# A change to a kernel

A Trainium2 kernel in Tile for eight cores. Each change is traced through the code before it is run; then its result is given, and at the end why.

## The inputs

From the reference program:

~~~python
kernel_name = 'mk_prb_d2_jaxref_r8_e7b4b1'
~~~

The reference program's inputs, by name, type and shape, before any split over the cores:

~~~text
L0_attn_x: bfloat16 [4, 1024, 128]
L0_attn_ln1_w: bfloat16 [128]
L0_attn_ln1_b: bfloat16 [128]
L0_attn_Wqk: bfloat16 [32, 128]
L0_attn_bqk: bfloat16 [32]
L0_attn_Wv: bfloat16 [256, 128]
L0_attn_bv: bfloat16 [256]
L0_attn_Wg: bfloat16 [256, 128]
L0_attn_bg: bfloat16 [256]
L0_attn_Wo: bfloat16 [128, 256]
L0_attn_bo: bfloat16 [128]
L0_attn_ln2_w: bfloat16 [128]
L0_attn_ln2_b: bfloat16 [128]
L0_attn_gamma: bfloat16 [4, 32]
L0_attn_beta: bfloat16 [4, 32]
L0_attn_pos_emb: bfloat16 [65]
L0_ffn_centroids: bfloat16 [64, 128]
L0_ffn_expert_biases: bfloat16 [64]
L0_ffn_Ws_up: bfloat16 [128, 64]
L0_ffn_Ws_down: bfloat16 [64, 128]
L0_ffn_W_up: bfloat16 [64, 128, 64]
L0_ffn_W_down: bfloat16 [64, 64, 128]
L1_attn_Wv: bfloat16 [128, 128]
L1_attn_bv: bfloat16 [128]
L1_attn_Wo: bfloat16 [128, 128]
L1_attn_bo: bfloat16 [128]
L1_ffn_gate_w: bfloat16 [8, 128]
L1_ffn_gate_b: bfloat16 [8]
L1_ffn_w0: bfloat16 [8, 256, 128]
L1_ffn_b0: bfloat16 [8, 256]
L1_ffn_w1: bfloat16 [8, 256, 128]
L1_ffn_b1: bfloat16 [8, 256]
L1_ffn_w2: bfloat16 [8, 128, 256]
L1_ffn_b2: bfloat16 [8, 128]
~~~

## The kernel

This version passes the check below. Parts that the changes do not touch are left out, as marked.

~~~python
from contextlib import ExitStack
import numpy as np
import ml_dtypes
from concourse import mybir, bass
from concourse.libnrt import PhysicalAddress, get_dma_mask_from_physical, logical_to_physical_core_id
BF = mybir.dt.bfloat16
HF = mybir.dt.float16
F32 = mybir.dt.float32
ACT = mybir.ActivationFunctionType
ALU = mybir.AluOpType
AX = mybir.AxisListType
EPS = 1e-5
# ... lines 13 to 26 left out
def _consts():
    c = np.zeros((128, 128 * 3 + 127), np.float32)
    c[:, 0:128] = np.eye(128)
    for m in range(128):
        h, d = divmod(m, 32)
# ... lines 32 to 37 left out
def _rope():
    pos = np.arange(1024, dtype=np.float32)
    inv = (np.float32(10000.0) ** (-np.arange(16, dtype=np.float32) / np.float32(16.0))).astype(np.float32)
    ang = (pos[:, None] * inv[None, :]).astype(np.float32)
    sin, cos = np.sin(ang), np.cos(ang)
    t = np.zeros((2, 128, 2, 512), np.float32)
    for half in range(2):
        for r in range(128):
# ... lines 46 to 51 stand in the diff
    phys = logical_to_physical_core_id(base + rank, arm.node_id_4, trn_type="TRN2")
    return phys, PhysicalAddress.from_phys(phys), get_dma_mask_from_physical(arm.pa.phys, phys)
def kernel(tc, ins, outs):
    nc = tc.nc
    V, S, T, P = nc.vector, nc.scalar, nc.tensor, nc.gpsimd
    sp = nc.sync
    out = outs[0]
    cst_d = nc.inline_tensor(_consts(), name="cst_tab")
    rope_d = nc.inline_tensor(_rope(), name="rope_tab")
    H2 = range(2)
    EN = mybir.EngineType
    with tc.sbuf_pool(name="per", bufs=1) as per, tc.psum_pool(name="ps", bufs=2) as ps, ExitStack() as st0, ExitStack() as st1, ExitStack() as st2:
        l0 = st0.enter_context(tc.sbuf_pool(name="l0", bufs=1))
        pools = {"wk": l0, "sb": l0}
        def big(name, shape=(128, 2, 512), dt=F32):
            return ps.tile(list(shape), dt, name=name, tag="big", bufs=2)
        def tp32(name):
            return ps.tile([128, 512], F32, name=name, tag="tp", bufs=2)
        def tpbf(name, shape, dt=BF):
            return ps.tile(shape, dt, name=name, tag="tp", bufs=2)
        def acc(name, shape=(128, 512)):
            return ps.tile(list(shape), F32, name=name, tag="acc", bufs=2)
        def keep(name, shape, dt=BF, bufs=1):
            return per.tile(list(shape), dt, name=name, bufs=bufs)
        def sb(name, shape, dt=BF):
            return pools["sb"].tile(list(shape), dt, name=name)
        def wkt(shape, dt, name, bufs=2):
            return pools["wk"].tile(list(shape), dt, name=name, bufs=bufs)
        def after(inst, earlier):
            tc.add_manual_dep(inst.ins, earlier.ins.name, mybir.DependencyInfo(mybir.DependencyClass.NoSync, mybir.DependencyReason.DATA), reason="order")
        ev = keep("ev", [128, 8, 512])
        evw = ev[:].rearrange("p a b -> p (a b)").bitcast(mybir.dt.uint32)
        kvr = keep("kvr", [64, 256], HF)
        xall = keep("xall", [128, 2, 512])
        wup = sb("wup", [128, 64, 64])
        wdn = sb("wdn", [128, 32, 128])
        wl1 = [keep("wl1%d" % k, [128, 8, 2, 128]) for k in range(3)]
        w0T, w1T, w2T = wl1
# ... lines 90 to 142 stand in the diff
            ld["gwn"] = sb("gwn", [8, 128])
            sp.dma_start(out=ld["gwn"][:], in_=ins["L1_ffn_gate_w"][:, :])
            ld["b01n"] = sb("b01n", [32, 128])
            sp.dma_start(out=ld["b01n"][0:16, :], in_=ins["L1_ffn_b0"][:, :].rearrange("e (c p) -> (e c) p", c=2))
            sp.dma_start(out=ld["b01n"][16:32, :], in_=ins["L1_ffn_b1"][:, :].rearrange("e (c p) -> (e c) p", c=2))
            ld["wv1n"] = sb("wv1n", [64, 128])
            sp.dma_start(out=ld["wv1n"][:], in_=ins["L1_attn_Wv"][:, :])
            ld["b2n"] = keep("b2n", [8, 128])
            sp.dma_start(out=ld["b2n"][:], in_=ins["L1_ffn_b2"][:, :])
            ld["bvb"] = keep("bvb", [128, 64])
            sp.dma_start(out=ld["bvb"][:], in_=ins["L1_attn_bv"][:].unsqueeze(0).to_broadcast([128, 64]))
            sp.dma_start(out=rows[:, 416:480], in_=ins["L1_attn_bv"][:].unsqueeze(0))
            sp.dma_start(out=rows[:, 480:608], in_=ins["L1_attn_bo"][:].unsqueeze(0))
# ... lines 156 to 171 stand in the diff
        def transp(dst, src):
            T.transpose(dst, src, (idh[:] if src.dtype == HF else ident)[0:src.shape[0], 0:src.shape[0]])
        def ln_stats(src3, name, n=4):
            st = keep("st_" + name, [128, n, 6], F32)
            mv = keep("mv_" + name, [128, n, 2], F32)
            for t in range(n):
                V.bn_stats(st[:, t, :], src3[:, t, :])
            for t in range(n):
                V.bn_aggr(mv[:, t, :], st[:, t, :])
            return mv
        def rstd_of(mv, name, n=4):
            ve = keep("ve_" + name, [128, n], F32)
            V.tensor_scalar(ve[:], mv[:, :, 1], 1.0, EPS, ALU.mult, ALU.add)
            rs = keep("rs_" + name, [128, n], F32)
            P.tensor_tensor(rs[:], ve[:], mhalf[:, 0:n], ALU.pow)
            return rs
        mv0 = ln_stats(x_sb, "l0", 4)
        rs0 = rstd_of(mv0, "l0", n=4)
        ve0b = sb("ve0b", [128, 4], F32)
        V.tensor_scalar(ve0b[:], mv0[:, :, 1], 1.0 + EPS, EPS * EPS, ALU.mult, ALU.add)
        rs0b = sb("rs0b", [128, 4], F32)
        P.tensor_tensor(rs0b[:], ve0b[:], mhalf[:, 0:4], ALU.pow)
        n_up = spread(wup[:].rearrange("p (r e) f -> p r (e f)", r=8), wupm[:].rearrange("p e f -> p (e f)"), 3)
        idf = keep("idf", [128, 128], F32)
# ... lines 196 to 209 stand in the diff
        pts = [acc("pt_xn0"), acc("pt_xn1")]
# ... lines 211 to 244 stand in the diff
        msk, wsel, wsum, wrec = r2([128, 2, 64], F32, "msk"), r2([128, 2, 64], F32, "wsel"), r2([128, 2], F32, "wsum"), r2([128, 2], F32, "wrec")
        cw, cwT = r2([128, 2, 64], HF, "cw"), r2([64, 256], HF, "cwT")
        vcol = sb("vcol", [128, 6], F32)
# ... lines 248 to 259 stand in the diff
        for t in H2:
            for h in H2:
# ... lines 262 to 271 stand in the diff
            V.tensor_scalar(wsum[h][:], wsum[h][:], 2e-8, None, ALU.add)
        for h in H2:
# ... lines 274 to 409 stand in the diff
                for c in range(2):
# ... lines 411 to 429 stand in the diff
        xbT32 = keep("xbT32", [128, 512], F32)
        gbc = [keep("gbc%d" % h, [128, 8, 256]) for h in H2]
        wgT8 = keep("wgT8", [8, 512])
        wg_d = [nc.dram_tensor("wg_d%d" % h, [8, 256], BF) for h in H2]
        bcol = keep("bcol", [128, 32], F32)
        gwT = keep("gwT", [128, 8], F32)
# ... lines 436 to 439 left out
        wop = keep("wop", [128, 16, 4, 32])
        woT1 = keep("woT1", [128, 16, 128])
        vaug = keep("vaug", [128, 8, 8, 32])
        wm = [sb("wm%d" % k, [128, 2, 128]) for k in range(3)]
        n_w = {}
        def w_prep(k):
# ... lines 446 to 452 stand in the diff
        def l1_small(ld):
            pw = tpbf("pw2", [128, 8, 128])
            transp(pw[:, 0, 0:32], ld["b01n"][:])
            transp(pw[:, 1, 0:8], ld["gwn"][:])
            transp(pw[:, 2, 0:64], ld["wv1n"][:])
            V.tensor_copy(bcol[:], pw[:, 0, 0:32])
            V.tensor_copy(gwT[:], pw[:, 1, 0:8])
            V.tensor_copy(wvT1[:], pw[:, 2, 0:64])
        def l1_pool(ld):
            P.memset(bvp[:], 0.0)
            P.tensor_copy(bvp[:, :, 0:8], rows[:, 416:480].rearrange("p (h j) -> p h j", j=8))
            P.memset(wvp[:], 0.0)
            P.tensor_copy(wvp[:, :, 0:8], wvT1[:].rearrange("p (h j) -> p h j", j=8))
            P.memset(vaug[:].rearrange("p a b c -> p (a b c)").bitcast(mybir.dt.uint32), 0)
            P.memset(vaug[:, :, :, 8:9], 1.0)
        def l1_pool2(ld):
            P.memset(wop[:].rearrange("p a b c -> p (a b c)").bitcast(mybir.dt.uint32), 0)
            P.tensor_copy(wop[:, :, :, 0:8], ld["wo1n"][:].rearrange("p (q j) -> p q j", j=8).unsqueeze(2).to_broadcast([128, 16, 4, 8]))
        def l1_bias():
            pbv = tp32("pbv")
            for s in H2:
                T.matmul(pbv[:, s:s + 1], bvp[:, 4 * s:4 * s + 4, :].rearrange("p a b -> p (a b)"), ones[:, 0:1], start=True, stop=True)
            V.tensor_copy(bvc[:], pbv[:, 0:2])
        def wo_prep(hlf):
            pw = tpbf("pw3", [128, 8, 128])
            for j in range(8):
# ... lines 479 to 485 stand in the diff
            mv1, rs1 = st["mv1"], st["rs1"]
            pt = tp32("pt_xb")
            for t in H2:
                V.tensor_scalar(xb32[:, 2 * h + t, :], x1[:, 2 * h + t, :], mv1[:, t, 0:1], rs1[:, t:t + 1], ALU.subtract, ALU.mult)
                T.transpose(pt[:, 128 * t:128 * t + 128], xb32[:, 2 * h + t, :], idf[:])
            S.copy(xbT[:, 256 * h:256 * h + 256], pt[:, 0:256])
            V.tensor_copy(xbT32[:, 256 * h:256 * h + 256], pt[:, 0:256])
        def l1_router(h, gb1):
            lgp = tp32("lgp")
            lgv = lgp[:, 0:16].rearrange("p (t e) -> p t e", e=8)
            for t in H2:
                T.matmul(lgv[:, t, :], xbT32[:, 256 * h + 128 * t:256 * h + 128 * t + 128], gwT[:], start=True, stop=True)
            lg = keep("lg%d" % h, [128, 2, 8], F32)
            V.tensor_tensor(lg[:], lgv, gb1[:].unsqueeze(1).to_broadcast([128, 2, 8]), ALU.add)
            srt = keep("srt%d" % h, [128, 2, 8], F32)
            for t in H2:
                V.max(srt[:, t, :], lg[:, t, :])
            df = keep("df%d" % h, [128, 2, 1], F32)
            V.tensor_tensor(df[:], srt[:, :, 0:1], srt[:, :, 1:2], ALU.subtract)
# ... lines 505 to 516 left out
            pt = tpbf("pt_wg", [8, 256])
# ... lines 518 to 523 left out
        def f_up(n):
            h, q = divmod(n, 4)
            xs = xbT[:, 256 * h:256 * h + 256]
            ph1 = big("ph1", (128, 4, 256))
            g1s[n] = keep("g1", [128, 4, 256], bufs=6)
            for j in range(4):
                T.matmul(ph1[:, j, :], w1T[:, 2 * q + j // 2, j % 2, :], xs, start=True, stop=True)
            for j in range(4):
                st["silu"] = S.activation(g1s[n][:, j, :], ph1[:, j, :], ACT.Silu, bias=bcol[:, 16 + 4 * q + j:17 + 4 * q + j])
        def f_gate(n):
            h, q = divmod(n, 4)
            g2s[n] = keep("g2", [128, 4, 256], bufs=3)
            eng = V if n in (0, 3, 6) else P
# ... lines 537 to 548 left out
        def f_init():
            y1 = acc("y1", (128, 4, 128))
            for t in range(4):
                T.matmul(y1[:, t, :], ones[:, 0:128], rows[:, 480:608], start=(t == 0), stop=False, skip_group_check=True)
            st["y1"] = y1
        def f_bias(h):
            for t in H2:
                T.matmul(st["y1"][:, 2 * h + t, :], wgT8[:, 256 * h + 128 * t:256 * h + 128 * t + 128], b2n[:], start=False, stop=False, skip_group_check=True)
        def f_down(n):
            h, q = divmod(n, 4)
            for j in range(4):
                for t in range(2):
                    T.matmul(st["y1"][:, 2 * h + t, :], ats[n][:, j, 128 * t:128 * t + 128], w2T[:, 2 * q + j // 2, j % 2, :],
                             start=False, stop=(q == 3 and j == 3), skip_group_check=True)
        pT = keep("pT", [128, 2, 2, 512])
        def heads(s, hf, eng):
            pp = tp32("pp")
            T.matmul(pp[:], wvp[:, 4 * s:4 * s + 4, :].rearrange("p a b -> p (a b)"), xall[:, hf, :], start=True, stop=True)
            if eng is S:
                S.activation(pT[:, s, hf, :], pp[:], ACT.Identity, bias=bvc[:, s:s + 1])
            else:
                V.tensor_scalar(pT[:, s, hf, :], pp[:], bvc[:, s:s + 1], None, ALU.add)
        def values(hf):
            pvt = tp32("pvt")
            pv4 = pvt[:, 0:256].rearrange("p (k n) -> p k n", k=4)
            for t in range(4):
# ... lines 575 to 634 stand in the diff
        w_wait(2)
        l1_norm_b(1)
        for arm in tc.SwitchCoreId([EN.Pool], n=512):
            r = arm.logical % 8
            _, pa, m = _peer(arm, r ^ 1)
            cc.remote_dma(xall[:, r % 2, :], xbT[:], remote_sem=cc.sems[1], pid=pa.pnc, routing_id=pa.rid, dma_engine_mask=m)
            P.tensor_copy(xall[:, r % 2, :], xbT[:])
            cc.wait_inc(cc.sems[1], bin(m).count("1"), acquire=[xall[:]])
        f_gate(0)
        f_up(4)
        l1_router(1, gb1)
        f_gate(1)
        f_lin(0)
        f_up(5)
# ... lines 649 to 672 left out
        l1 = st0.enter_context(tc.sbuf_pool(name="l1", bufs=1, reuse_waits="tile"))
# ... lines 674 to 688 left out
        def scores(step, u):
# ... lines 690 to 693 left out
            for (i, j0, n) in chunks[ci]:
                for g in (2 * u, 2 * u + 1):
                    T.matmul(sc[:, g % 2, off:off + 128 * n], pTs[32 * g:32 * g + 32, 128 * i:128 * i + 128],
                             pTs[32 * g:32 * g + 32, 128 * j0:128 * (j0 + n)], start=True, stop=True, tile_position=(32 * g, 0),
                             skip_group_check=True)
# ... lines 699 to 775 left out
        def exact_attention():
            osf = wkt([128, 2, 1024], BF, "osf", bufs=1)
            with tc.For_i(0, 1024, 128) as q0:
                for s in range(2):
# ... lines 780 to 783 left out
                    for g in range(4):
# ... lines 785 to 799 left out
                        for k in range(8):
                            T.matmul(avx[32 * g:32 * g + 32, 0:128], vaug[:, k, 4 * s + g, :], Ext[:, k, :], start=(k == 0), stop=(k == 7),
                                     tile_position=(0, 32 * g), skip_group_check=True)
# ... lines 803 to 824 left out
        def drain_av(s_max, before):
            while avq and avq[0][0] < before and avq[0][1] <= s_max:
                _, s, kind, arg = avq.pop(0)
# ... lines 828 to 863 left out
        for qi in range(16):
            w0, u = qi // 2, qi % 2
            for g in range(4):
                T.matmul(pw_[g // 2][:, g % 2, 0:128], woT1[32 * g:32 * g + 8, qi, :],
                         onv[32 * g:32 * g + 8, :, u, :, w0, :], start=(qi == 0), stop=(qi == 15), tile_position=(32 * g, 0),
                         skip_group_check=True)
        yT = sb("yT", [128, 4, 4, 32])
        for k in range(2):
            dst = yT[:, :, 2 * k:2 * k + 2, :].rearrange("e t g w -> e g t w")
            src = pw_[k][:, :, 0:128].rearrange("e g (t w) -> e g t w", t=4)
# ... lines 874 to 882 left out
        for arm in tc.SwitchCoreId([mybir.EngineType.Pool], n=512):
            r = arm.logical % 8
            _, pa, m = _peer(arm, 0)
            cc.remote_dma(ev[:, r, :], fin[:].rearrange("p a b -> p (a b)"), remote_sem=cc.sems[2], pid=pa.pnc, routing_id=pa.rid, dma_engine_mask=m)
            if r == 0:
                tot = 0
                for q in range(8):
                    src, _, _ = _peer(arm, q)
                    tot += bin(get_dma_mask_from_physical(src, arm.pa.phys)).count("1")
                cc.wait_inc(cc.sems[2], tot, acquire=[ev[:]])
        st1.close()
        st2.close()
        sp.dma_start(out=out[:, :, :].rearrange("b (h p u) d -> p (b h) (u d)", h=4, u=2), in_=ev[:].rearrange("p r (s f) -> p (r s) f", s=2))
~~~

## The check

Each version is built for the chip and then run in the instruction-level simulator with its race detector on. The run must end, and the outputs must be finite and agree with the reference within bounds. A version can fail by a data race, a semaphore race, a deadlock, NaN or inf, wrong values, a read of memory that it has not written, or a refusal by the build. The simulator fills memory that was never written with NaN and refuses most reads of bytes that still belong to an earlier tile. Tile gives a tile its slot at its first write; tiles of one tag take their slots in the order in which the code first writes them, while other ready work may be reordered; a deadlock over slots is found when the kernel is built. The race detector takes semaphore waits and drains, with what follows from them, as order. Queue order serves between TensorE's matmuls and transposes, except in the row-tile case below; on another engine it does not order a compute instruction's write after an earlier compute instruction's read, whatever the distance. It also counts as data races, when nothing orders them, two engines on one PSUM bank and 32-partition quadrant, reads included; two matmuls from different row tiles of one tiling mode into one bank and quadrant; and two Pool instructions in which different Q7 cores both read or both write the same 16 partitions, the cores being counted from each operand's start partition. A wait on an engine's compute instruction covers its earlier compute instructions. Most reads of SBUF or PSUM bytes last written under another tensor's name are refused, padding included.

## Change 1, to the kernel above

~~~diff
--- before.py
+++ after.py
@@ -46,6 +46,8 @@
             d = r % 32
             t[half, r, 0] = cos[half * 512:(half + 1) * 512, d % 16]
             t[half, r, 1] = sin[half * 512:(half + 1) * 512, d % 16] * (-1.0 if d < 16 else 1.0)
+            if r >= 64:
+                t[half, r] /= 64.0
     return t.reshape(256, 1024).astype(np.float16)
 def _peer(arm, rank):
     base = arm.logical - arm.logical % 8
@@ -90,53 +92,53 @@
         ms = st1.enter_context(tc.manual_schedule(engines={EN.PE, EN.Activation, EN.DVE, EN.Pool, EN.SP}))
         x_sb = sb("x_sb", [128, 4, 128])
         sp.dma_start(out=x_sb[:].rearrange("p (s u) d -> p s u d", s=2), in_=ins["L0_attn_x"][0, :, :].rearrange("(s p u) d -> p s u d", s=2, u=2))
-        cst = keep("cst", [128, 128 * 3 + 127])
-        sp.dma_start(out=cst[:], in_=cst_d[:, :])
-        ident, perm, bsel = cst[:, 0:128], cst[:, 128:256], cst[:, 256:384]
         cent = sb("cent", [64, 128])
         S.dma_start(out=cent[:], in_=ins["L0_ffn_centroids"][:, :])
         wupm = sb("wupm", [128, 8, 64])
         sp.dma_start(out=wupm[:], in_=ins["L0_ffn_W_up"][:, :, :].rearrange("e d f -> d e f"))
-        wvn = sb("wvn", [128, 2, 128])
-        sp.dma_start(out=wvn[:], in_=ins["L0_attn_Wv"][:, :].rearrange("(c p) d -> p c d", c=2))
         eb = sb("eb", [128, 64])
         S.dma_start(out=eb[:], in_=ins["L0_ffn_expert_biases"][:].unsqueeze(0).to_broadcast([128, 64]))
-        wgn = sb("wgn", [128, 2, 128])
-        sp.dma_start(out=wgn[:], in_=ins["L0_attn_Wg"][:, :].rearrange("(c p) d -> p c d", c=2))
-        wqkn = sb("wqkn", [32, 128])
-        S.dma_start(out=wqkn[:], in_=ins["L0_attn_Wqk"][:, :])
+        S.preload_act_table_set("silu_and_others")
+        cst = keep("cst", [128, 128 * 3 + 127])
+        sp.dma_start(out=cst[:], in_=cst_d[:, :])
+        ident, perm, bsel = cst[:, 0:128], cst[:, 128:256], cst[:, 256:384]
         vrow = sb("vrow", [6, 128])
         S.dma_start(out=vrow[0:1, :], in_=ins["L0_attn_ln1_w"][:].unsqueeze(0))
         S.dma_start(out=vrow[1:2, :], in_=ins["L0_attn_ln1_b"][:].unsqueeze(0))
         S.dma_start(out=vrow[2:3, :], in_=ins["L0_attn_gamma"][:, :].rearrange("h d -> (h d)").unsqueeze(0))
         S.dma_start(out=vrow[3:4, :], in_=ins["L0_attn_beta"][:, :].rearrange("h d -> (h d)").unsqueeze(0))
         S.dma_start(out=vrow[4:6, :], in_=ins["L0_attn_bg"][:].rearrange("(c p) -> c p", c=2))
+        wdnm = sb("wdnm", [128, 4, 128])
+        wqkn = sb("wqkn", [32, 128])
+        sp.dma_start(out=wqkn[:], in_=ins["L0_attn_Wqk"][:, :])
+        wvn = sb("wvn", [128, 2, 128])
+        sp.dma_start(out=wvn[:], in_=ins["L0_attn_Wv"][:, :].rearrange("(c p) d -> p c d", c=2))
+        wgn = sb("wgn", [128, 2, 128])
+        sp.dma_start(out=wgn[:], in_=ins["L0_attn_Wg"][:, :].rearrange("(c p) d -> p c d", c=2))
+        pe_col = sb("pe_col", [33, 1])
+        sp.dma_start(out=pe_col[:], in_=ins["L0_attn_pos_emb"][0:33].unsqueeze(1))
         rows = keep("rows", [1, 1024])
         sp.dma_start(out=rows[:, 0:32], in_=ins["L0_attn_bqk"][:].unsqueeze(0))
         sp.dma_start(out=rows[:, 32:288], in_=ins["L0_attn_bv"][:].unsqueeze(0))
-        wdnm = sb("wdnm", [128, 4, 128])
         sp.dma_start(out=wdnm[:], in_=ins["L0_ffn_W_down"][:, :, :].rearrange("e f d -> (e f) d").rearrange("(k p) d -> p k d", p=128))
-        pe_col = sb("pe_col", [33, 1])
-        sp.dma_start(out=pe_col[:], in_=ins["L0_attn_pos_emb"][0:33].unsqueeze(1))
-        wn = sb("wn", [128, 6, 128])
-        sp.dma_start(out=wn[:, 2:4, :], in_=ins["L1_ffn_w1"][0, :, :].rearrange("(c p) d -> p c d", c=2))
         rope = sb("rope", [128, 2, 512], HF)
         pid = sp.partition_id()
         sp.dma_start(out=rope[:], in_=rope_d[bass.ds((pid % 2) * 128, 128), :].rearrange("p (a n) -> p a n", a=2))
-        sp.dma_start(out=wn[:, 0:2, :], in_=ins["L1_ffn_w0"][0, :, :].rearrange("(c p) d -> p c d", c=2))
-        sp.dma_start(out=wn[:, 4:6, :], in_=ins["L1_ffn_w2"][0, :, :].rearrange("d (c p) -> d c p", c=2))
         wsu = sb("wsu", [128, 64])
         sp.dma_start(out=wsu[:], in_=ins["L0_ffn_Ws_up"][:, :])
+        wsd = sb("wsd", [64, 128])
+        sp.dma_start(out=wsd[:], in_=ins["L0_ffn_Ws_down"][:, :])
         won = sb("won", [128, 256])
         sp.dma_start(out=won[:], in_=ins["L0_attn_Wo"][:, :])
-        wsd = sb("wsd", [64, 128])
-        sp.dma_start(out=wsd[:], in_=ins["L0_ffn_Ws_down"][:, :])
+        sp.dma_start(out=rows[:, 608:736], in_=ins["L0_attn_ln2_b"][:].unsqueeze(0))
+        wn = sb("wn", [128, 6, 128])
         ln2w = sb("ln2w", [128, 128])
-        sp.dma_start(out=ln2w[:], in_=ins["L0_attn_ln2_w"][:].unsqueeze(0).to_broadcast([128, 128]))
         def late_loads():
             ld = {}
-            ld["ln2b"] = sb("ln2b", [128, 128])
-            sp.dma_start(out=ld["ln2b"][:], in_=ins["L0_attn_ln2_b"][:].unsqueeze(0).to_broadcast([128, 128]))
+            sp.dma_start(out=wn[:, 2:4, :], in_=ins["L1_ffn_w1"][0, :, :].rearrange("(c p) d -> p c d", c=2))
+            sp.dma_start(out=wn[:, 0:2, :], in_=ins["L1_ffn_w0"][0, :, :].rearrange("(c p) d -> p c d", c=2))
+            sp.dma_start(out=wn[:, 4:6, :], in_=ins["L1_ffn_w2"][0, :, :].rearrange("d (c p) -> d c p", c=2))
+            sp.dma_start(out=ln2w[:], in_=ins["L0_attn_ln2_w"][:].unsqueeze(0).to_broadcast([128, 128]))
             sp.dma_start(out=rows[:, 288:416], in_=ins["L0_attn_bo"][:].unsqueeze(0))
             ld["gb1"] = keep("gb1", [128, 8])
             sp.dma_start(out=ld["gb1"][:], in_=ins["L1_ffn_gate_b"][:].unsqueeze(0).to_broadcast([128, 8]))
@@ -156,16 +158,24 @@
             ld["wo1n"] = keep("wo1n", [128, 128])
             sp.dma_start(out=ld["wo1n"][:], in_=ins["L1_attn_Wo"][:, :])
             return ld
-        S.preload_act_table_set("silu_and_others")
         V.memset(evw[:, 0:1024], 0)
         P.memset(evw[:, 1024:2048], 0)
         mhalf = keep("mhalf", [128, 8], F32)
         P.memset(mhalf[:], -0.5)
+        ones = keep("ones", [1, 512])
+        P.memset(ones[:], 1.0)
+        btab = sb("btab", [128, 128])
+        P.memset(btab[:], -1e30)
+        kvx = sb("kvx", [64, 256], HF)
+        P.memset(kvx[:], 0.0)
         cc = st2.enter_context(tc.collective(replica_groups=GROUP, shared_outs=[kvr[:], xall[:], ev[:], wup[:], wdn[:]] + [w[:] for w in wl1], sems=8))
-        def swap(dst, src, sem):
+        def swap_send(dst, src, sem):
             for arm in tc.SwitchCoreId([EN.Pool], n=512):
                 _, pa, m = _peer(arm, (arm.logical % 8) ^ 1)
                 cc.remote_dma(dst, src, remote_sem=cc.sems[sem], pid=pa.pnc, routing_id=pa.rid, dma_engine_mask=m)
+        def swap_wait(dst, sem):
+            for arm in tc.SwitchCoreId([EN.Pool], n=512):
+                _, pa, m = _peer(arm, (arm.logical % 8) ^ 1)
                 cc.wait_inc(cc.sems[sem], bin(m).count("1"), acquire=[dst])
         def spread(dst, src, sem):
             return cc.remote_dma_broadcast_einops(dst, src, remote_sem=cc.sems[sem], repeat="R p f -> S p R f")
@@ -196,14 +206,12 @@
         V.tensor_copy(idf[:], ident)
         idh = keep("idh", [128, 128], HF)
         V.tensor_copy(idh[:], ident)
-        ones = keep("ones", [1, 512])
-        P.memset(ones[:], 1.0)
-        btab = sb("btab", [128, 128])
-        P.memset(btab[:], -1e30)
         pw = tpbf("pw0", [128, 8, 128])
         transp(pw[:, 0, 0:64], cent[:])
         centT = sb("centT", [128, 64], F32)
         V.tensor_copy(centT[:], pw[:, 0, 0:64])
+        sel = sb("sel", [64, 32, 64])
+        V.tensor_copy(sel[:], ident[0:64, 0:32].unsqueeze(2).to_broadcast([64, 32, 64]))
         xn32 = sb("xn32", [128, 4, 128], F32)
         xnT32 = sb("xnT32", [128, 512], F32)
         xnT = sb("xnT", [128, 512], HF)
@@ -211,34 +219,62 @@
         for t in range(4):
             V.tensor_scalar(xn32[:, t, :], x_sb[:, t, :], mv0[:, t, 0:1], rs0[:, t:t + 1], ALU.subtract, ALU.mult)
             T.transpose(pts[t // 2][:, 128 * (t % 2):128 * (t % 2) + 128], xn32[:, t, :], idf[:])
-        nb = sb("nb", [128, 4], F32)
-        V.scalar_tensor_tensor(nb[:], mv0[:, :, 0], -1.0, rs0b[:], ALU.mult, ALU.mult)
         for h in H2:
             V.tensor_copy(xnT32[:, 256 * h:256 * h + 256], pts[h][:, 0:256])
             S.copy(xnT[:, 256 * h:256 * h + 256], pts[h][:, 0:256])
+        xh = sb("xh", [128, 4, 128], HF)
+        for t in range(4):
+            P.tensor_scalar(xh[:, t, :], x_sb[:, t, :], mv0[:, t, 0:1], rs0b[:, t:t + 1], ALU.subtract, ALU.mult)
+        cc.wait_inc(cc.sems[3], n_up, acquire=[wup[:]])
+        n_dn = spread(wdn[:].rearrange("p (r e) f -> p r (e f)", r=8), wdnm[:].rearrange("p e f -> p (e f)"), 4)
         affs = [acc("aff%d" % h, (128, 2, 64)) for h in H2]
         for t in range(4):
             T.matmul(affs[t // 2][:, t % 2, :], xnT32[:, 128 * t:128 * t + 128], centT[:], start=True, stop=True)
-        xh = sb("xh", [128, 4, 128], HF)
-        for t in range(4):
-            S.activation(xh[:, t, :], x_sb[:, t, :], ACT.Identity, scale=rs0b[:, t:t + 1], bias=nb[:, t:t + 1])
-        pw = big("pw1", (128, 16, 128), BF)
-        for c in H2:
-            transp(pw[:, c, :], wvn[:, c, :])
-        for c in H2:
-            transp(pw[:, 2 + c, :], wgn[:, c, :])
-        transp(pw[:, 4, 0:32], wqkn[:])
-        transp(pw[:, 5, 0:6], vrow[:])
-        pxh = tpbf("pt_xh", [128, 512], HF)
-        for t in range(4):
-            transp(pxh[:, 128 * t:128 * t + 128], xh[:, t, :])
-        pb = tp32("pb")
-        T.matmul(pb[0:1, 0:127], pe_col[:], cst[0:33, 384:511], start=True, stop=True)
-        vr = sb("vr", [1, 127])
-        toe = nc.dram_tensor("toe", [64, 127], BF)
-        toe_view = toe[:, :].rearrange("a b -> (a b)")[63:63 + 64 * 126].rearrange("(i j) -> i j", j=126)[:, 0:64]
+        bqk4 = sb("bqk4", [1, 4, 32])
+        P.tensor_copy(bqk4[:], rows[:, 0:32].unsqueeze(1).to_broadcast([1, 4, 32]))
+        yffs, hss, hws = {}, {}, {}
         cwb = {}
         cw_d = [nc.dram_tensor("cw_d%d" % h, [64, 256], HF) for h in H2]
+        def shared_up(h):
+            yffs[h] = acc("yff%d" % h, (128, 2, 128))
+            psh = tp32("psh")
+            T.matmul(psh[0:64, 0:256], wsu[:], xnT[:, 256 * h:256 * h + 256], start=True, stop=True)
+            hsh = wkt([64, 256], HF, "hsh")
+            S.activation(hsh[:], psh[0:64, 0:256], ACT.Silu)
+            return hsh
+        def shared_down(h, hsh):
+            for t in range(2):
+                T.matmul(yffs[h][:, t, :], ident, x_sb[:, 2 * h + t, :], start=(t == 0), stop=False, skip_group_check=True)
+                T.matmul(yffs[h][:, t, :], ones[:, 0:128], rows[:, 608:736], start=False, stop=False, skip_group_check=True)
+                T.matmul(yffs[h][:, t, :], hsh[:, 128 * t:128 * t + 128], wsd[:], start=False, stop=False, skip_group_check=True)
+        def up(k):
+            h, q = divmod(k, 8)
+            pu = big("pu", (128, 4, 256))
+            for j in range(4):
+                kk = 4 * q + j
+                T.matmul(pu[:, j, :], wup[:, 2 * kk:2 * kk + 2, :].rearrange("p a b -> p (a b)"), xnT[:, 256 * h:256 * h + 256], start=True, stop=True)
+            hss[k] = wkt([128, 4, 256], HF, "hs", bufs=8)
+            S.activation(hss[k][:].rearrange("p a b -> p (a b)"), pu[:].rearrange("p a b -> p (a b)"), ACT.Silu)
+        def mul_ps(k):
+            h, q = divmod(k, 8)
+            hws[k] = wkt([128, 4, 256], HF, "hw", bufs=4)
+            for i in H2:
+                pc = tp32("pc")
+                for j in H2:
+                    kk = 4 * q + 2 * i + j
+                    T.matmul(pc[:, 256 * j:256 * j + 256], sel[:, 2 * kk:2 * kk + 2, :].rearrange("p a b -> p (a b)"), cwT[h][:], start=True, stop=True)
+                V.tensor_tensor(hws[k][:, 2 * i:2 * i + 2, :], hss[k][:, 2 * i:2 * i + 2, :], pc[:].rearrange("p (a b) -> p a b", a=2), ALU.mult)
+        def mul(k, eng):
+            h, q = divmod(k, 8)
+            hws[k] = wkt([128, 4, 256], HF, "hw", bufs=4)
+            eng.tensor_tensor(hws[k][:], hss[k][:], cwb[h, q // 4][:, 4 * (q % 4):4 * (q % 4) + 4, :], ALU.mult)
+        def down(k):
+            h, q = divmod(k, 8)
+            for j in range(4):
+                kk = 4 * q + j
+                for t in range(2):
+                    T.matmul(yffs[h][:, t, :], hws[k][:, j, 128 * t:128 * t + 128], wdn[:, kk, :], start=False, stop=(kk == 31), skip_group_check=True)
+        st = {}
         def r2(shape, dt, name):
             return [wkt(shape, dt, name) for h in H2]
         biased, th, top8, repl = r2([128, 2, 64], F32, "biased"), r2([128, 2, 64], F32, "th"), r2([128, 2, 8], F32, "top8"), r2([128, 2, 64], F32, "repl")
@@ -248,12 +284,30 @@
         wqkT = sb("wqkT", [128, 4, 32])
         x1T = sb("x1T", [128, 512], HF)
         wvgT = sb("wvgT", [128, 4, 128])
+        wvT, wgT = wvgT[:, 0:2, :], wvgT[:, 2:4, :]
+        vr = sb("vr", [1, 127])
+        toe = nc.dram_tensor("toe", [64, 127], BF)
+        toe_view = toe[:, :].rearrange("a b -> (a b)")[63:63 + 64 * 126].rearrange("(i j) -> i j", j=126)[:, 0:64]
         for h in H2:
-            if h == 0:
-                V.tensor_copy(vr[:], pb[0:1, 0:127])
-                sp.dma_start(out=toe[:, :].unsqueeze(0), in_=vr[:].unsqueeze(1).to_broadcast([1, 64, 127]))
             V.tensor_tensor(biased[h][:], affs[h][:], eb[:].unsqueeze(1).to_broadcast([128, 2, 64]), ALU.add)
             S.activation(th[h][:], affs[h][:], ACT.Tanh, scale=0.5)
+        up(0)
+        pxh = tpbf("pt_xh", [128, 512], HF)
+        for t in range(4):
+            transp(pxh[:, 128 * t:128 * t + 128], xh[:, t, :])
+        pw1 = tpbf("pw1", [128, 6, 128])
+        for c in H2:
+            transp(pw1[:, c, :], wvn[:, c, :])
+        for c in H2:
+            transp(pw1[:, 2 + c, :], wgn[:, c, :])
+        transp(pw1[:, 4, 0:32], wqkn[:])
+        transp(pw1[:, 5, 0:6], vrow[:])
+        S.copy(vcol[:], pw1[:, 5, 0:6])
+        S.copy(wqkT[:], pw1[:, 4, 0:32].unsqueeze(1).to_broadcast([128, 4, 32]))
+        S.activation(x1T[:].rearrange("d (s p u) -> d s u p", s=2, u=2), pxh[:].rearrange("d (s u p) -> d s u p", s=2, u=2),
+                     ACT.Identity, scale=vcol[:, 0:1], bias=vcol[:, 1:2])
+        up(1)
+        S.copy(wvgT[:], pw1[:, 0:4, :])
         for t in H2:
             for h in H2:
                 V.max(top8[h][:, t, :], biased[h][:, t, :])
@@ -262,10 +316,8 @@
                 V.match_replace(repl[h][:, t, :], top8[h][:, t, :], biased[h][:, t, :], -3.0e38)
         for h in H2:
             V.tensor_tensor(msk[h][:], repl[h][:], biased[h][:], ALU.not_equal)
-        V.tensor_copy(vcol[:], pw[:, 5, 0:6])
         for h in H2:
             V.scalar_tensor_tensor(wsel[h][:], th[h][:], 1.0, msk[h][:], ALU.add, ALU.mult)
-        V.tensor_copy(wqkT[:], pw[:, 4, 0:32].unsqueeze(1).to_broadcast([128, 4, 32]))
         for h in H2:
             V.reduce_sum(wsum[h][:], wsel[h][:], AX.X)
         for h in H2:
@@ -274,136 +326,102 @@
             V.reciprocal(wrec[h][:], wsum[h][:])
         for h in H2:
             V.tensor_tensor(cw[h][:], wsel[h][:], wrec[h][:].unsqueeze(2).to_broadcast([128, 2, 64]), ALU.mult)
-        pcw = tpbf("pt_cw", [64, 512], HF)
+        pb = tp32("pb")
+        T.matmul(pb[0:1, 0:127], pe_col[:], cst[0:33, 384:511], start=True, stop=True)
+        pq = tp32("pq")
+        T.matmul(pq[:], wqkT[:].rearrange("p a b -> p (a b)"), x1T[:], start=True, stop=False)
+        T.matmul(pq[:], bqk4[:].rearrange("p a b -> p (a b)"), ones[:], start=False, stop=True)
+        qk = sb("qk", [128, 512], HF)
+        S.activation(qk[:], pq[:], ACT.Silu)
+        up(2)
+        pcw = ps.tile([64, 512], HF, name="pt_cw", tag="acc", bufs=2)
         for h in H2:
             for t in H2:
                 transp(pcw[:, 256 * h + 128 * t:256 * h + 128 * t + 128], cw[h][:, t, :])
-        V.tensor_scalar(x1T[:].rearrange("d (s p u) -> d s u p", s=2, u=2), pxh[:].rearrange("d (s u p) -> d s u p", s=2, u=2),
-                        vcol[:, 0:1], vcol[:, 1:2], ALU.mult, ALU.add)
         for h in H2:
             V.tensor_copy(cwT[h][:], pcw[:, 256 * h:256 * h + 256])
             sp.dma_start(out=cw_d[h][:, :], in_=cwT[h][:])
-        for a in H2:
-            sp.dma_start(out=btab[64 * a:64 * a + 64, 64 * a:64 * a + 64], in_=toe_view)
+        V.tensor_copy(vr[:], pb[0:1, 0:127])
+        sp.dma_start(out=toe[:, :].unsqueeze(0), in_=vr[:].unsqueeze(1).to_broadcast([1, 64, 127]))
         def cw_load(h, q):
             cwb[h, q] = wkt([128, 16, 256], HF, "cwb", bufs=3)
             for a in H2:
                 src = cw_d[h][:, :].rearrange("(k a) n -> a k n", a=2)[a:a + 1, 16 * q:16 * q + 16, :].to_broadcast([64, 16, 256])
                 sp.dma_start(out=cwb[h, q][64 * a:64 * a + 64, :, :], in_=src)
-        cw_load(0, 0)
         cw_load(0, 1)
+        for a in H2:
+            sp.dma_start(out=btab[64 * a:64 * a + 64, 64 * a:64 * a + 64], in_=toe_view)
         cw_load(1, 0)
-        V.tensor_copy(wvgT[:], pw[:, 0:4, :])
-        wvT, wgT = wvgT[:, 0:2, :], wvgT[:, 2:4, :]
-        bqk4 = sb("bqk4", [1, 4, 32])
-        P.tensor_copy(bqk4[:], rows[:, 0:32].unsqueeze(1).to_broadcast([1, 4, 32]))
-        kvx = sb("kvx", [64, 256], HF)
-        P.memset(kvx[:], 0.0)
-        n_dn = spread(wdn[:].rearrange("p (r e) f -> p r (e f)", r=8), wdnm[:].rearrange("p e f -> p (e f)"), 4)
-        cc.wait_inc(cc.sems[3], n_up, acquire=[wup[:]])
-        pq = tp32("pq")
-        T.matmul(pq[:], wqkT[:].rearrange("p a b -> p (a b)"), x1T[:], start=True, stop=False)
-        T.matmul(pq[:], bqk4[:].rearrange("p a b -> p (a b)"), ones[:], start=False, stop=True)
-        qk = sb("qk", [128, 512], HF)
-        S.activation(qk[:], pq[:], ACT.Silu)
+        cw_load(1, 1)
         hh = sb("hh", [128, 512], HF)
-        V.tensor_scalar(hh[:], qk[:], vcol[:, 2:3], vcol[:, 3:4], ALU.mult, ALU.add)
-        pv = big("pv")
-        pvv = pv[:].rearrange("p a (c n) -> p (a c) n", c=2)
-        for b in range(4):
-            T.matmul(pvv[:, b, :], x1T[:, 128 * b:128 * b + 128], wvT.rearrange("p a b -> p (a b)"), start=True, stop=False)
-            T.matmul(pvv[:, b, :], ones[:, 0:128], rows[:, 32:288], start=False, stop=True)
         vtok = sb("vtok", [128, 4, 256], HF)
-        S.activation(vtok[:].rearrange("p a b -> p (a b)"), pv[:].rearrange("p a b -> p (a b)"), ACT.Silu)
-        phs = tp32("phs")
-        T.matmul(phs[:], perm, hh[:], start=True, stop=True)
         r1 = sb("r1", [128, 512], HF)
-        P.tensor_tensor(r1[:], hh[:], rope[:, 0, :], ALU.mult)
         r2_ = sb("r2_", [128, 512], HF)
-        V.tensor_tensor(r2_[:], phs[:], rope[:, 1, :], ALU.mult)
         ra = sb("ra", [64, 512], HF)
         rb = sb("rb", [64, 512], HF)
-        pg = big("pg")
         gate = sb("gate", [128, 2, 512], HF)
-        for c in range(2):
-            T.matmul(pg[:, c, :], wgT[:, c, :], x1T[:], start=True, stop=True)
-            S.activation(gate[:, c, :], pg[:, c, :], ACT.Silu, bias=vcol[:, 4 + c:5 + c])
-        yffs, hss, hws = {}, {}, {}
-        def shared_up(h):
-            yffs[h] = acc("yff%d" % h, (128, 2, 128))
-            psh = tp32("psh")
-            T.matmul(psh[0:64, 0:256], wsu[:], xnT[:, 256 * h:256 * h + 256], start=True, stop=True)
-            hsh = wkt([64, 256], HF, "hsh")
-            S.activation(hsh[:], psh[0:64, 0:256], ACT.Silu)
-            return hsh
-        def shared_down(h, hsh):
-            for t in range(2):
-                T.matmul(yffs[h][:, t, :], hsh[:, 128 * t:128 * t + 128], wsd[:], start=(t == 0), stop=False, skip_group_check=True)
-        def up(k):
-            h, q = divmod(k, 8)
-            pu = big("pu", (128, 4, 256))
-            for j in range(4):
-                kk = 4 * q + j
-                T.matmul(pu[:, j, :], wup[:, 2 * kk:2 * kk + 2, :].rearrange("p a b -> p (a b)"), xnT[:, 256 * h:256 * h + 256], start=True, stop=True)
-            hss[k] = wkt([128, 4, 256], HF, "hs", bufs=8)
-            S.activation(hss[k][:].rearrange("p a b -> p (a b)"), pu[:].rearrange("p a b -> p (a b)"), ACT.Silu)
-        def mul(k):
-            h, q = divmod(k, 8)
-            hws[k] = wkt([128, 4, 256], HF, "hw", bufs=4)
-            eng = P if q in (2, 6) else V
-            eng.tensor_tensor(hws[k][:], hss[k][:], cwb[h, q // 4][:, 4 * (q % 4):4 * (q % 4) + 4, :], ALU.mult)
-        def down(k):
-            h, q = divmod(k, 8)
-            for j in range(4):
-                kk = 4 * q + j
-                for t in range(2):
-                    T.matmul(yffs[h][:, t, :], hws[k][:, j, 128 * t:128 * t + 128], wdn[:, kk, :], start=False, stop=(kk == 31), skip_group_check=True)
-        st = {}
+        def g_v():
+            pv = big("pv")
+            pvv = pv[:].rearrange("p a (c n) -> p (a c) n", c=2)
+            for b in range(4):
+                T.matmul(pvv[:, b, :], x1T[:, 128 * b:128 * b + 128], wvT.rearrange("p a b -> p (a b)"), start=True, stop=False)
+                T.matmul(pvv[:, b, :], ones[:, 0:128], rows[:, 32:288], start=False, stop=True)
+            S.activation(vtok[:].rearrange("p a b -> p (a b)"), pv[:].rearrange("p a b -> p (a b)"), ACT.Silu)
+        def g_hh():
+            V.tensor_scalar(hh[:], qk[:], vcol[:, 2:3], vcol[:, 3:4], ALU.mult, ALU.add)
+            phs = tp32("phs")
+            T.matmul(phs[:], perm, hh[:], start=True, stop=True)
+            P.tensor_tensor(r1[:], hh[:], rope[:, 0, :], ALU.mult)
+            st["phs"] = phs
         def g_rope():
+            V.tensor_tensor(r2_[:], st["phs"][:], rope[:, 1, :], ALU.mult)
             V.tensor_tensor(ra[:], r1[0:64, :], r2_[0:64, :], ALU.add)
             V.tensor_tensor(rb[:], r1[64:128, :], r2_[64:128, :], ALU.add)
+        def g_gate():
+            pg = big("pg")
+            for c in range(2):
+                T.matmul(pg[:, c, :], wgT[:, c, :], x1T[:], start=True, stop=True)
+                S.activation(gate[:, c, :], pg[:, c, :], ACT.Silu, bias=vcol[:, 4 + c:5 + c])
         def g_quad():
             psq = tp32("psq")
+            T.matmul(psq[:], ident, btab[:].unsqueeze(1).to_broadcast([128, 4, 128]), start=True, stop=False, skip_group_check=True)
             for b in range(4):
-                T.matmul(psq[:, 128 * b:128 * b + 128], rb[0:32, 128 * b:128 * b + 128], ra[0:32, 128 * b:128 * b + 128], start=True, stop=True)
+                T.matmul(psq[:, 128 * b:128 * b + 128], rb[0:32, 128 * b:128 * b + 128], ra[0:32, 128 * b:128 * b + 128], start=False, stop=True, skip_group_check=True)
             pt = tpbf("pt_lk", [128, 4, 32], HF)
             for b in range(4):
                 T.transpose(pt[:, b, :], rb[32:64, 128 * b:128 * b + 128], idh[32:64, 32:64], tile_position=(32, 0))
             lktok = sb("lktok", [128, 4, 32], HF)
-            V.tensor_scalar(lktok[:], pt[:], 1.0 / 1024.0, None, ALU.mult)
-            att = sb("att", [128, 4, 128], F32)
-            V.scalar_tensor_tensor(att[:], psq[:].rearrange("p (a b) -> p a b", a=4), 1.0 / 64.0,
-                                   btab[:].unsqueeze(1).to_broadcast([128, 4, 128]), ALU.mult, ALU.add)
-            st["lktok"], st["att"] = lktok, att
+            S.mul(lktok[:], pt[:], 1.0 / 16.0)
+            att2 = sb("att2", [128, 4, 128], HF)
+            psv = psq[:].rearrange("p (a b) -> p a b", a=4)
+            V.scalar_tensor_tensor(att2[:], psv, 0.0, psv, ALU.max, ALU.mult)
+            st["lktok"], st["att2"] = lktok, att2
         def g_kv():
             pkv = tp32("pkv")
             for b in range(4):
                 T.matmul(pkv[32:64, 0:256], st["lktok"][:, b, :], vtok[:, b, :], start=(b == 0), stop=(b == 3), tile_position=(0, 32))
-            V.tensor_copy(kvx[32:64, :], pkv[32:64, 0:256])
-            swap(kvr[:], kvx[:], 0)
-            att2 = sb("att2", [128, 4, 128], HF)
-            V.scalar_tensor_tensor(att2[:], st["att"][:], 0.0, st["att"][:], ALU.max, ALU.mult)
-            st["att2"] = att2
+            S.copy(kvx[32:64, :], pkv[32:64, 0:256])
+            swap_send(kvr[:], kvx[:], 0)
         def g_wo():
             pw = tpbf("pwo", [128, 2, 128])
             for c in H2:
                 transp(pw[:, c, :], won[:, 128 * c:128 * c + 128])
             woT = sb("woT", [128, 2, 128])
-            V.tensor_copy(woT[:], pw[:])
+            S.copy(woT[:], pw[:])
             st["woT"] = woT
-        def g_out():
-            po = [tp32("po0"), tp32("po1")]
-            kvs = sb("kvs", [64, 256], HF)
-            V.tensor_tensor(kvs[32:64, :], kvx[32:64, :], kvr[32:64, :], ALU.add)
-            og = sb("og", [128, 2, 512], HF)
-            for c in range(2):
-                for b in range(4):
-                    T.matmul(po[c][:, 128 * b:128 * b + 128], vtok[:, b, 128 * c:128 * c + 128], st["att2"][:, b, :], start=(b == 0), stop=False, skip_group_check=True)
-                T.matmul(po[c][:], kvs[32:64, 128 * c:128 * c + 128], ra[32:64, :], start=False, stop=True, skip_group_check=True, tile_position=(32, 0))
-                V.tensor_tensor(og[:, c, :], po[c][:], gate[:, c, :], ALU.mult)
-            st["og"] = og
-        def g_proj(ln2b):
-            og, woT = st["og"], st["woT"]
+        kvs = sb("kvs", [64, 256], HF)
+        og = sb("og", [128, 2, 512], HF)
+        def g_out(c):
+            if c == 0:
+                V.tensor_tensor(kvs[32:64, :], kvx[32:64, :], kvr[32:64, :], ALU.add)
+            po = tp32("po")
+            for b in range(4):
+                T.matmul(po[:, 128 * b:128 * b + 128], vtok[:, b, 128 * c:128 * c + 128], st["att2"][:, b, :], start=(b == 0), stop=False, skip_group_check=True)
+            T.matmul(po[:], kvs[32:64, 128 * c:128 * c + 128], ra[32:64, :], start=False, stop=True, skip_group_check=True, tile_position=(32, 0))
+            V.tensor_tensor(og[:, c, :], po[:], gate[:, c, :], ALU.mult)
+        ylw = sb("ylw", [128, 4, 128], F32)
+        def g_proj():
+            woT = st["woT"]
             pyt = tp32("py")
             py = pyt[:].rearrange("p (t d) -> p t d", t=4)
             for t in range(4):
@@ -411,19 +429,9 @@
                     T.matmul(py[:, t, :], og[:, c, 256 * (t // 2):256 * (t // 2) + 256].rearrange("e (p u) -> e u p", u=2)[:, t % 2, :], woT[:, c, :], start=(c == 0), stop=False)
                 T.matmul(py[:, t, :], ones[:, 0:128], rows[:, 288:416], start=False, stop=True)
             mvy = ln_stats(py, "y")
-            rsy = rstd_of(mvy, "y")
-            ylw = sb("ylw", [128, 4, 128], F32)
+            st["rsy"] = rstd_of(mvy, "y")
             for t in range(4):
                 V.scalar_tensor_tensor(ylw[:, t, :], py[:, t, :], mvy[:, t, 0:1], ln2w[:], ALU.subtract, ALU.mult)
-            st["ylw"], st["rsy"] = ylw, rsy
-        def g_xb(ln2b):
-            xb2 = sb("xb2", [128, 4, 128], F32)
-            P.tensor_tensor(xb2[:], x_sb[:], ln2b[:].unsqueeze(1).to_broadcast([128, 4, 128]), ALU.add)
-            st["xb2"] = xb2
-        yl = sb("yl", [128, 4, 128], F32)
-        def g_yl():
-            for t in range(4):
-                V.scalar_tensor_tensor(yl[:, t, :], st["ylw"][:, t, :], st["rsy"][:, t:t + 1], st["xb2"][:, t, :], ALU.mult, ALU.add)
         x1 = keep("x1", [128, 4, 128], F32)
         xb32 = keep("xb32", [128, 4, 128], F32)
         xbT = keep("xbT", [128, 512])
@@ -446,7 +454,7 @@
             pw = tpbf("pwl", [128, 2, 128])
             for j in H2:
                 transp(pw[:, j, :], wn[:, 2 * k + j, :])
-            V.tensor_copy(wm[k][:], pw[:])
+            S.copy(wm[k][:], pw[:])
             n_w[k] = spread(wl1[k][:].rearrange("p e j h -> p e (j h)"), wm[k][:].rearrange("p j h -> p (j h)"), 5 + k)
         def w_wait(k):
             cc.wait_inc(cc.sems[5 + k], n_w[k], acquire=[wl1[k][:]])
@@ -479,7 +487,8 @@
                 transp(pw[:, j, :], wop[:, 8 * hlf + j, :, :].rearrange("p a b -> p (a b)"))
             V.tensor_copy(woT1[:, 8 * hlf:8 * hlf + 8, :], pw[:])
         def l1_norm_a(h):
-            V.tensor_tensor(x1[:, 2 * h:2 * h + 2, :], yffs[h][:], yl[:, 2 * h:2 * h + 2, :], ALU.add)
+            for t in H2:
+                V.scalar_tensor_tensor(x1[:, 2 * h + t, :], ylw[:, 2 * h + t, :], st["rsy"][:, 2 * h + t:2 * h + t + 1], yffs[h][:, t, :], ALU.mult, ALU.add)
             mv1 = ln_stats(x1[:, 2 * h:2 * h + 2, :], "l1%d" % h, 2)
             st["mv1"], st["rs1"] = mv1, rstd_of(mv1, "l1%d" % h, n=2)
         def l1_norm_b(h):
@@ -575,60 +584,84 @@
                 T.matmul(pv4[:, t, :], xall[:, hf, 128 * t:128 * t + 128], wvT1[:], start=True, stop=True)
             V.tensor_tensor(vaug[:, 4 * hf:4 * hf + 4, :, 0:8], pv4.rearrange("p k (h j) -> p k h j", j=8),
                             bvb[:].rearrange("p (h j) -> p h j", j=8).unsqueeze(1).to_broadcast([128, 4, 8, 8]), ALU.add)
-        hsh = None
-        ld = None
-        for k in range(22):
-            if k in (0, 8):
-                hsh = shared_up(k // 8)
-            if k < 16:
-                up(k)
-            if k in (3, 11):
-                shared_down(k // 8, hsh)
-            if k == 0:
-                g_rope()
-            if k == 9:
-                cw_load(1, 1)
-            if k == 1:
-                w_prep(1)
-                ld = late_loads()
-                b2n, bvb, gb1 = ld["b2n"], ld["bvb"], ld["gb1"]
-            if k == 2:
-                g_quad()
-            if k == 3:
-                g_kv()
-                w_prep(0)
-                cc.wait_inc(cc.sems[4], n_dn, acquire=[wdn[:]])
-            if k == 4:
-                w_prep(2)
-                g_xb(ld["ln2b"])
-                g_wo()
-            m = k - 5 if k < 16 else k - 5
-            if 0 <= m < 16:
-                mul(m)
-            if k == 6:
-                g_out()
-            if k == 8:
-                g_proj(ld["ln2b"])
-            if k == 9:
-                l1_small(ld)
-                g_yl()
-            if k == 10:
-                l1_pool(ld)
-            if k == 12:
-                l1_bias()
-            d = k - 6
-            if 0 <= d < 16:
-                down(d)
-            if d == 7:
-                l1_norm_a(0)
-            if d == 8:
-                l1_norm_b(0)
-                w_wait(1)
-            if d == 9:
-                f_init()
-                l1_router(0, gb1)
-            if d in (10, 11, 12, 13):
-                f_up(d - 10)
+        mul_ps(0)
+        g_hh()
+        hsh = shared_up(0)
+        up(3)
+        g_v()
+        mul_ps(1)
+        g_rope()
+        shared_down(0, hsh)
+        cc.wait_inc(cc.sems[4], n_dn, acquire=[wdn[:]])
+        up(4)
+        mul_ps(2)
+        g_quad()
+        down(0)
+        up(5)
+        mul_ps(3)
+        g_kv()
+        g_gate()
+        ld = late_loads()
+        b2n, bvb, gb1 = ld["b2n"], ld["bvb"], ld["gb1"]
+        down(1)
+        up(6)
+        g_wo()
+        mul(4, V)
+        mul(5, P)
+        down(2)
+        up(7)
+        w_prep(1)
+        mul(6, V)
+        swap_wait(kvr[:], 0)
+        down(3)
+        hsh = shared_up(1)
+        up(8)
+        w_prep(0)
+        g_out(0)
+        mul(7, V)
+        down(4)
+        g_out(1)
+        shared_down(1, hsh)
+        up(9)
+        w_prep(2)
+        down(6)
+        down(5)
+        mul(8, V)
+        up(10)
+        g_proj()
+        down(7)
+        mul(9, V)
+        l1_small(ld)
+        up(11)
+        down(8)
+        l1_norm_a(0)
+        mul(10, V)
+        up(12)
+        down(9)
+        l1_norm_b(0)
+        mul(11, P)
+        mul(12, V)
+        up(13)
+        down(10)
+        l1_router(0, gb1)
+        w_wait(1)
+        f_init()
+        up(14)
+        mul(13, V)
+        l1_pool(ld)
+        down(12)
+        up(15)
+        l1_bias()
+        mul(14, V)
+        f_up(0)
+        down(11)
+        down(13)
+        mul(15, V)
+        f_up(1)
+        down(14)
+        f_up(2)
+        down(15)
+        f_up(3)
         l1_norm_a(1)
         f_bias(0)
         w_wait(0)
~~~

### Trace

1. The diff, hunk by hunk.
- `_rope`: rows 64..127 divided by 64.
- Loads: reordered. `rows[:, 608:736]` now takes `ln2_b`. The `wn` and `ln2w` loads move into `late_loads`.
- Pool memsets of `ones`, `btab` and `kvx` move up. `swap` splits into `swap_send` and `swap_wait` on semaphore 0.
- `sel` [64,32,64] is added. `xh` moves to Pool, and the `wup` wait and `wdn` spread move earlier.
- FFN helpers move up. `mul_ps` uses tag "tp", `shared_down` adds two matmuls, and `mul` takes an engine.
- `pw1` moves from "big" to "tp", and `pt_cw` from "tp" to "acc". Copies move to ScalarE, and `cw_load(0, 0)` goes.
- `g_quad` adds the bias in PSUM and computes `att2` directly. `g_out` is split in two, and `xb2` and `yl` go.
- `l1_norm_a` reads `ylw`, `rsy` and `yffs`. The loop over k becomes straight code.

2. Does the 1/64 scaling stay consistent? `rb` takes `r1[64:128]` and `r2_[64:128]`, and both products use `rope`, so all of `rb` carries 1/64. The old quad path multiplied by 1/64; the new one does not. The old `lktok` used 1/1024; the new one uses 1/16, and 1/64 × 1/16 = 1/1024. The factors agree.

3. Is every moved load written before its first read? `w_prep(1)` reads `wn` after `late_loads()`. `g_proj` reads `ln2w` and `rows[:, 288:416]` later still. `shared_down(0)` reads `rows[:, 608:736]`, loaded at the front. `bqk4` reads `rows[:, 0:32]`, loaded before. Closed by those positions and Tile's dependencies.

4. `mul_ps`: does `sel` select the right experts? `sel[p, e, f]` is 1 where p == e, for e in 0..31. For k=0, i=0, j=0, kk=0: the columns are experts 0 and 1, 64 each, so `pc` partitions 0..63 hold `cwT` row 0 and 64..127 row 1. That matches the `(k a)` layout of `cwb`. For k=3, i=1, j=1: kk=15, slice 30:32, the last rows. For k=4..7, `q // 4` is 1, so `cwb[0, 1]`; k=8..11 use `cwb[1, 0]`, and 12..15 `cwb[1, 1]`. These are three loads in three buffers, and none reads the removed `cwb[0, 0]`. One input of its `tensor_tensor` is SBUF and one PSUM, which is legal.

5. Tag "tp", two slots. `pw0` is freed by `centT`; `pxh` and `pw1` hold both. `x1T` frees the first and `wvgT` the second; then come `pb` and `pq`. `vr` and `qk` free those before the `pc` tiles are needed. Does `phs` block `mul_ps(1)`? `phs` is held until `r2_` in `g_rope`, behind the `mul_ps(1)` VectorE work. `psh` takes the other slot and is freed by `hsh`; both `pc` tiles then pass in turn through that one slot, each freed by its own `tensor_tensor`. Slots come from the free pool, so no cycle forms.

6. Tag "acc": `pt_xn0`, `pt_xn1`, `aff0`, `aff1`, `pt_cw`, `yff0`, `yff1`, `y1`. `pt_cw` follows the reads of `aff0`. `yff0` is first written in `shared_down(0)`, and `yff1` in `shared_down(1)` after `pt_cw` is drained. `f_init` writes `y1` after `l1_norm_a(0)` has read `yff0`. Tag "hw", four slots: `mul(4)` follows `down(0)`; `mul(8)` follows downs 4, 6 and 5; after `down(12)` and `mul(14)` the live ones are 11, 13 and 14. Tag "hs", eight slots: `up(8)` follows `mul_ps(0)`, and `up(15)` follows `mul(7)`. No cycle.

7. Accumulation in `yff`. For h=0 the t=0 identity matmul has `start=True` and clears the bank; t=1 then overwrites its disjoint columns because its bits are clear. The residual `x_sb`, the `ln2_b` row and the FFN sums add. `down(7)` is the last for h=0 and precedes `l1_norm_a(0)`; `down(15)` precedes `l1_norm_a(1)`. `ylw * rsy + yff` reproduces the old sum with one PSUM input. Sound.

8. The swap: `swap_send` follows the `kvx[32:64]` copy; `swap_wait` acquires `kvr` before `g_out(0)` forms `kvs`. Pool between them issues `mul(5, P)` and `w_prep(1)`, and neither touches semaphore 0 or `kvr`. `kvx` is only read after sending. Closed by the `wait_inc`.

9. `g_quad`, the PSUM bias. The identity matmul with `start=True` writes 512 columns of `psq`, so one bank. The four K=32 matmuls then add 128 columns each. Entries of -1e30 stay finite in fp32, and `ident` gives 0 × -1e30 = 0. All these are TensorE, in queue order. The bias is right.

10. `g_quad`, the read-out:
`V.scalar_tensor_tensor(att2[:], psv, 0.0, psv, ALU.max, ALU.mult)`.
Both tensor operands are `psv`, a view of `psq`, made by `tp32` in the PSUM pool. Is this legal? The Trainium skill's PSUM page states that a VectorE instruction takes at most one tensor input from PSUM, and that with two, trn2 reads the second as zeros without an error. The exceptions are pointer scalars and the two MATCH_VALUE_LOAD pairs; 0.0 is an immediate and does not count. The removed code first put `att` into SBUF and then multiplied `att` by itself there, so it had one PSUM input only.

11. Its consequence: with in0 = psv = 3.0 and in1 read as 0, the result is max(3, 0) × 0 = 0; a masked entry gives 0 × 0 = 0. `att2` is zero everywhere. In `g_out` the four matmuls `vtok × att2` per c contribute nothing, so only the `kvs` linear term reaches `po`, and `og` lacks the quadratic attention. The value stays finite. Whether a builder check refuses the operands first is not shown.

12. Remaining places. `P.tensor_scalar` for `xh` has SBUF operands only. `S.mul` of `pt` and `S.copy` of `pkv` read one PSUM operand each, into SBUF. `kvs`, `ra` and `rb` keep their input pairs in one start quadrant. `sel` adds 4096 bytes per partition, while `xb2`, `yl` and `att` free 2048 each. Nothing else fails.

13. Weighing: ordering, slots and accumulation close. The remaining fault is the double PSUM read of step 10, met on every schedule; it gives finite wrong attention. A refusal at build is the lesser possibility, and a pass remains possible if the double read is served as written or the lost term falls within the bounds. The forecast is wrong values.

Verdict before the run: it gives wrong values (chance of passing: 36 in 100).

### Result

The version was refused by the build.

~~~text
AssertionError: scalar_tensor_tensor: in0 and in1 cannot both be in PSUM; an instruction reads at most one non-scalar input from PSUM (copy one to SBUF first)
~~~

## Trying a fix

Step 10 found it. The message's in0 and in1 of `scalar_tensor_tensor` are both `psv`, the view of PSUM tile `psq`. A repair can put one copy in SBUF: clamp `psv` once into a float32 tile `att`, then square that tile. No other printed VectorE line reads two PSUM tensors.

~~~diff
--- before.py
+++ after.py
@@ -395,5 +395,7 @@
             att2 = sb("att2", [128, 4, 128], HF)
             psv = psq[:].rearrange("p (a b) -> p a b", a=4)
-            V.scalar_tensor_tensor(att2[:], psv, 0.0, psv, ALU.max, ALU.mult)
+            att = sb("att", [128, 4, 128], F32)
+            V.tensor_scalar(att[:], psv, 0.0, None, ALU.max)
+            V.tensor_tensor(att2[:], att[:], att[:], ALU.mult)
             st["lktok"], st["att2"] = lktok, att2
         def g_kv():
~~~

The clamp reads one PSUM tensor and the square reads only SBUF. Since max(x, 0) × x equals max(x, 0) squared, the values stand, and masked entries become 0. `att` costs 2048 bytes per partition; `sel` adds 4096, while `xb2` and `yl` free 4096, so space should hold. `psq` is still freed by VectorE at the same place. The build stopped early, so a later slot or race fault may have been hidden; a pass is somewhat likelier than not. Chance of passing: 64 in 100.

The patched version passed the check.

The pass confirms the cause: with `psv` read by one operand only, the build goes through and the outputs agree with the reference; the patched version was not run on a chip. The patch cures the fault. It keeps the bias in PSUM and gives up only the direct squaring from PSUM, at the price of the tile `att` and one more VectorE instruction. The printed code shows no other place to mend.

## Why change 1 failed

The deciding rule is the one that step 10 takes from the Trainium skill's PSUM page, a limit of one PSUM tensor input for a VectorE instruction, and the builder enforces it as well. Before the change, `att` was formed from `psq` in PSUM and `btab` in SBUF, and the squaring read `st["att"][:]` twice from SBUF. Adding the bias in PSUM made that staging tile look unnecessary, though it also kept the squaring legal.

On a chip. The build refuses this version, so no program exists and nothing reaches a chip.

The trace in hindsight. Steps 10 and 11 found the right line and the right rule. The error is in how the failure was taken to appear. Step 11 followed the second operand to zeros and said "Whether a builder check refuses the operands first is not shown"; step 13 then ranked a refusal as "the lesser possibility". That assumed that an operand placement fixed at build time would reach execution. The printed code shows `psq` coming from `tp32`, hence from `ps`, so the memory of both operands is known when the instruction is built, and the check's list names "a refusal by the build" as a failure. An illegal operand pair visible there called for a forecast of a refusal by the build, before any value was computed.

Step 5 is right as far as it goes, but it follows the slots only through `mul_ps(1)`: for the later tiles of tag "tp", from those of `mul_ps(2)` and `psq` on, "Slots come from the free pool, so no cycle forms" is asserted rather than derived. The build's refusal settles nothing about that or about steps 6 to 9. The patched version differs from the failing one only in the squaring and passed, so no deadlock or other failure arose there.

To carry over. When a change drops an SBUF staging tile so that a VectorE instruction reads a PSUM result directly, count its tensor inputs in PSUM, the same tile named twice included; the output and pointer scalars do not count. More than one breaks the VectorE limit (the MATCH_VALUE_LOAD pairs of step 10 aside), and for `scalar_tensor_tensor` the build refuses it before any value is computed.
